# A change to a kernel

A Trainium2 kernel in Tile for eight cores. Each change is traced through the code before it is run; then its result is given, and at the end why.

## The inputs

From the reference program:

~~~python
kernel_name = 'mk_recurrent_d1_jaxref_r8_78caa7'
~~~

The reference program's inputs, by name, type and shape, before any split over the cores:

~~~text
L0_attn_hidden_states: bfloat16 [2, 1024, 512]
L0_attn_in_proj_w: bfloat16 [10304, 512]
L0_attn_conv_weight: bfloat16 [6144, 4]
L0_attn_conv_bias: bfloat16 [6144]
L0_attn_dt_bias: bfloat16 [64]
L0_attn_A_log: bfloat16 [64]
L0_attn_D: bfloat16 [64]
L0_attn_norm_weight: bfloat16 [4096]
L0_attn_out_proj_w: bfloat16 [512, 4096]
L0_ffn_lora_A: bfloat16 [8, 16, 512]
L0_ffn_lora_B: bfloat16 [8, 512, 16]
L0_ffn_W: bfloat16 [512, 512]
L0_ffn_bias: bfloat16 [512]
L0_ffn_lora_weights: bfloat16 [8]
~~~

## The kernel

This version passes the check below.

~~~python
from contextlib import ExitStack
import concourse.bass as bass
from concourse import mybir
from concourse.kernels.custom_comms.mesh import (
    tile_mesh_allgather_device,
    tile_mesh_reducescatter_device,
)
dt = mybir.dt
ALU = mybir.AluOpType
AF = mybir.ActivationFunctionType
BF = dt.bfloat16
F32 = dt.float32
ALL = ("core_a", "core_b", "hbm")
RG = [list(range(8))]
B, L, DM = 2, 1024, 512
NBLK, CPB, Q = 4, 4, 128
LOG_FLOOR = -87.0
NEG = -30000.0
def input_shard_spec():
    return {
        "L0_attn_dt_bias": (ALL,),
        "L0_attn_A_log": (ALL,),
        "L0_attn_D": (ALL,),
        "L0_attn_norm_weight": (ALL,),
        "L0_attn_out_proj_w": (None, ALL),
        "L0_ffn_lora_B": (None, ALL, None),
        "L0_ffn_W": (ALL, None),
        "L0_ffn_bias": (ALL,),
    }
def kernel(tc, ins, outs):
    nc = tc.nc
    V, S, G, T = nc.vector, nc.scalar, nc.gpsimd, nc.tensor
    X = ins["L0_attn_hidden_states"]
    W = ins["L0_attn_in_proj_w"]
    CW, CB_ = ins["L0_attn_conv_weight"], ins["L0_attn_conv_bias"]
    out = outs[0]
    pid = nc.partition_id()
    ET = mybir.EngineType
    with ExitStack() as es:
        cp = es.enter_context(tc.sbuf_pool(name="const", bufs=1))
        wp = es.enter_context(tc.sbuf_pool(name="work", bufs=2))
        kp = es.enter_context(tc.sbuf_pool(name="chunk", bufs=3))
        pmm = es.enter_context(tc.psum_pool(name="pmm", bufs=4))
        psm = es.enter_context(tc.psum_pool(name="psm", bufs=1))
        py = es.enter_context(tc.psum_pool(name="py", bufs=1))
        pos = es.enter_context(tc.psum_pool(name="pos", bufs=1))
        pto = es.enter_context(tc.psum_pool(name="pto", bufs=1))
        xs = [cp.tile([128, CPB, DM], BF, name=f"xs{n}") for n in range(NBLK)]
        xT = [cp.tile([128, CPB * 4, Q], BF, name=f"xT{n}") for n in range(NBLK)]
        wT = {nm: cp.tile([128, 4, r], BF, name=f"wT{nm}") for nm, r in (("c", 128), ("b", 128), ("x", 512), ("z", 512))}
        hb = cp.tile([128, 6, 2, 3 + L], BF, name="hb")
        Gt = cp.tile([128, 16, 128], BF, name="Gt")
        R = cp.tile([128, 8, CPB, 128], BF, name="R")
        ones = cp.tile([128, 128], BF, name="ones")
        mh = cp.tile([128, 4], F32, name="mh")
        eps = cp.tile([128, 1], F32, name="eps")
        sq = cp.tile([128, 512], BF, name="sq")
        w0 = cp.tile([128, 4], F32, name="w0")
        ident = cp.tile([128, 128], BF, name="ident")
        triu = cp.tile([128, 128], BF, name="triu")
        tril = cp.tile([128, 128], BF, name="tril")
        diag = cp.tile([128, 4, 3, 128], BF, name="diag")
        gm = cp.tile([128, 63], BF, name="gm")
        wdf = cp.tile([128, 4, 72], BF, name="wdf")
        Aneg = cp.tile([128, 8], F32, name="Aneg")
        woT = cp.tile([128, 4, DM], BF, name="woT")
        xcol = cp.tile([128, 16, 64], BF, name="xcol")
        Sst = [cp.tile([128, 512], BF, name=f"Sst{i}") for i in range(2)]
        blk = [dict() for _ in range(NBLK)]
        ck = [dict() for _ in range(16)]
        def load_x(n, c0, c1, eng):
            b, hf = divmod(n, 2)
            eng.dma_start(out=xs[n][:, c0:c1],
                          in_=X[b, hf * 512 + c0 * 128:hf * 512 + c1 * 128, :].rearrange("(c p) d -> p c d", p=128))
        def load_wT(nm, off, rows):
            nc.sync.dma_start_transpose(wT[nm][:], W[bass.ds(pid * rows + off, rows), :])
        def small(name, shape, src, eng):
            t = cp.tile(shape, BF, name=name)
            eng.dma_start(out=t[:], in_=src)
            return t
        bc128 = lambda k, w: ins[k][:].unsqueeze(0).broadcast_to([128, w])
        def pool_diag():
            for bk in range(4):
                G.tensor_tensor(out=diag[:, bk], in0=ident[:].unsqueeze(1).broadcast_to([128, 3, 128]),
                                in1=cwx[:, bk, 1:4].unsqueeze(2).broadcast_to([128, 3, 128]), op=ALU.mult)
        def pool_mask():
            G.affine_select(out=gm[:], in_=ones[:, 0:63], compare_op=ALU.is_ge, fill=0.0, base=-2,
                            pattern=[[-2, 63]], channel_multiplier=1)
            for cmp, fill, base, pat, cm in (
                    (ALU.is_ge, 0.0, 0, [[0, 8], [1, 128]], -2),
                    (ALU.is_ge, 0.0, 1, [[0, 8], [-1, 128]], 2),
                    (ALU.not_equal, 1.0, -64, [[-1, 8], [0, 128]], 1),
                    (ALU.not_equal, 1.0, -72, [[-1, 8], [0, 128]], 1)):
                G.affine_select(out=R[:, :, 0, :], in_=R[:, :, 0, :], compare_op=cmp, fill=fill, base=base, pattern=pat, channel_multiplier=cm)
        def prep_small_weights():
            lbT = cp.tile([128, 64], BF, name="lbT")
            pl = psm.tile([128, 512], BF, name="psm")
            T.transpose(pl[:, 0:64], lbs[:].rearrange("o n r -> o (n r)"), ident[0:64, 0:64])
            S.copy(out=lbT[:], in_=pl[:, 0:64])
            pw = pmm.tile([128, 512], F32, name="pmm")
            pwv = pw[:, 0:288].rearrange("p (k o) -> p k o", k=4)
            for k in range(4):
                ks = slice(k * 128, (k + 1) * 128)
                T.matmul(pwv[:, k, 8:72], lhsT=wf_n[:, ks], rhs=ident[0:64, 0:64], start=True, stop=False)
                T.matmul(pwv[:, k, 8:72], lhsT=la_n[:, ks], rhs=lbT[:], start=False, stop=True)
                T.matmul(pwv[:, k, 0:8], lhsT=wdt_n[:, ks], rhs=ident[0:8, 0:8], start=True, stop=True)
            S.copy(out=wdf[:], in_=pwv)
        def ln_stats(n, cs):
            w = len(cs)
            st = wp.tile([128, w, 6], F32, name=f"st{w}")
            mv = wp.tile([128, w, 2], F32, name=f"mv{w}")
            rs = wp.tile([128, w], F32, name=f"rs{w}")
            for i, c in enumerate(cs):
                V.bn_stats(out=st[:, i], in_=xs[n][:, c])
            for i, c in enumerate(cs):
                V.bn_aggr(out=mv[:, i], in_=st[:, i])
            if n < 2:
                S.activation(out=rs[:], in_=mv[:, :, 1], func=AF.Ln, bias=eps[:])
                S.activation(out=rs[:], in_=rs[:], func=AF.Exp, scale=-0.5)
            else:
                V.tensor_scalar(out=rs[:], in0=mv[:, :, 1], scalar1=1e-5, scalar2=None, op0=ALU.add)
                G.tensor_tensor(out=rs[:], in0=rs[:], in1=mh[:, 0:w], op=ALU.pow)
            return n, cs, mv, rs
        def ln_norm(n, cs, mv, rs, only):
            for i, c in enumerate(cs):
                if i in only:
                    V.tensor_scalar(out=xs[n][:, c], in0=xs[n][:, c], scalar1=mv[:, i, 0:1], scalar2=rs[:, i:i + 1],
                                    op0=ALU.subtract, op1=ALU.mult)
        def ln_apply(n, cs, mv, rs, only=range(4)):
            ln_norm(n, cs, mv, rs, only)
            c0, c1 = cs[0], cs[-1] + 1
            nc.sync.dma_start_transpose(xT[n][:, c0 * 4:c1 * 4], xs[n][:, c0:c1].rearrange("p c d -> p (c d)"))
        def xTk(n, k):
            return xT[n][:].rearrange("p (c k) t -> p c k t", k=4)[:, :, k, :]
        def dtffn(n):
            d = blk[n]
            d["v"] = cp.tile([128, CPB, 8], F32, name=f"dtv{n}")
            d["fpre"] = cp.tile([128, CPB, 64], F32, name=f"fpre{n}")
            p = psm.tile([128, 512], F32, name="psm")
            pv = p[:, 0:288].rearrange("p (c o) -> p c o", c=CPB)
            for c in range(CPB):
                for k in range(4):
                    T.matmul(pv[:, c, :], lhsT=xT[n][:, c * 4 + k, :], rhs=wdf[:, k, :], start=(k == 0), stop=(k == 3))
            V.tensor_tensor(out=d["v"][:], in0=pv[:, :, 0:8],
                            in1=dtb[:].unsqueeze(1).broadcast_to([128, CPB, 8]), op=ALU.add)
            V.tensor_tensor(out=d["fpre"][:], in0=pv[:, :, 8:72],
                            in1=fb[:].unsqueeze(1).broadcast_to([128, CPB, 64]), op=ALU.add)
        def nle():
            S.preload_act_table_set("natural_log_exp_and_others")
        def D_neg(n):
            d = blk[n]
            d["na"] = na = cp.tile([128, CPB, 8], F32, name=f"dtna{n}")
            V.scalar_tensor_tensor(out=na[:], in0=d["v"][:], scalar=-1.0, in1=d["v"][:], op0=ALU.mult, op1=ALU.min)
        def D_chain(n, mid=()):
            mid = list(mid)
            step = lambda: mid and mid.pop(0)()
            d = blk[n]
            mk = lambda nm, t=F32: cp.tile([128, CPB, 8], t, name=f"{nm}{n}")
            v, na = d["v"], d["na"]
            S.activation(out=na[:], in_=na[:], func=AF.Exp)
            S.activation(out=na[:], in_=na[:], func=AF.Ln, bias=1.0)
            step()
            d["dt"] = dtp = mk("dtp")
            V.scalar_tensor_tensor(out=dtp[:], in0=v[:], scalar=0.0, in1=na[:], op0=ALU.max, op1=ALU.add)
            step()
            da = mk("da")
            V.tensor_tensor(out=da[:], in0=dtp[:], in1=Aneg[:].unsqueeze(1).broadcast_to([128, CPB, 8]), op=ALU.mult)
            V.tensor_scalar(out=da[:], in0=da[:], scalar1=LOG_FLOOR, scalar2=None, op0=ALU.max)
            step()
            d["dah"] = dah = cp.tile([128, 2, CPB, 8], BF, name=f"dah{n}")
            V.tensor_copy(out=dah[:, 0], in_=da[:])
            V.tensor_tensor(out=dah[:, 1], in0=da[:], in1=dah[:, 0], op=ALU.subtract)
            d["ldt"] = ldt = mk("ldt")
            V.tensor_scalar(out=ldt[:], in0=dtp[:], scalar1=1e-18, scalar2=None, op0=ALU.max)
        def D_ldt(n):
            S.activation(out=blk[n]["ldt"][:], in_=blk[n]["ldt"][:], func=AF.Ln)
        def D_cums(n):
            d = blk[n]
            p = psm.tile([128, 512], F32, name="psm")
            dah = d["dah"]
            W8 = CPB * 8
            for i, m in enumerate((triu, tril, ones)):
                for j in range(2):
                    T.matmul(p[:, i * W8:(i + 1) * W8], lhsT=m[:], rhs=dah[:, j].rearrange("p c h -> p (c h)"),
                             start=(j == 0), stop=(j == 1))
            cv = p[:, 0:W8].rearrange("p (c h) -> p c h", c=CPB)
            gs = Gt[:, n * CPB:(n + 1) * CPB]
            q = d["ldt"]
            V.scalar_tensor_tensor(out=q[:], in0=cv, scalar=-1.0, in1=q[:], op0=ALU.mult, op1=ALU.add)
            V.tensor_scalar(out=gs[:, :, 96:104], in0=cv, scalar1=-1.0, scalar2=None, op0=ALU.mult)
            V.scalar_tensor_tensor(out=gs[:, :, 104:112], in0=cv, scalar=-1.0, in1=gs[:, :, 96:104],
                                   op0=ALU.mult, op1=ALU.subtract)
            V.tensor_copy(out=gs[:, :, 64:72], in_=q[:])
            V.tensor_tensor(out=gs[:, :, 72:80], in0=q[:], in1=gs[:, :, 64:72], op=ALU.subtract)
            d["ewd"] = ewd = cp.tile([128, 3, CPB, 8], F32, name=f"ewd{n}")
            S.activation(out=ewd[:].rearrange("p a c h -> p (a c h)"), in_=p[:, 0:3 * W8], func=AF.Exp)
            d["wdt"] = wdt = cp.tile([128, CPB, 8], BF, name=f"wdt{n}")
            V.tensor_tensor(out=wdt[:], in0=ewd[:, 1], in1=d["dt"][:], op=ALU.mult)
            d["dec"] = dec = cp.tile([128, CPB, 8], BF, name=f"dec{n}")
            V.tensor_copy(out=dec[:], in_=ewd[:, 2])
        def segT(n):
            d = blk[n]
            p = psm.tile([128, CPB, 128], BF, name="psm")
            for c in range(CPB):
                T.transpose(p[:, c, :], Gt[:, n * CPB + c, :], ident[:])
            d["ls"] = ls = wp.tile([128, CPB, 128], BF, name="ls")
            V.tensor_copy(out=ls[:], in_=p[:])
            for i in range(2):
                nc.sync.dma_start(out=R[80 + i:81 + i], in_=ls[96 + 8 * i:104 + 8 * i])
            d["Lm"] = wp.tile([128, CPB, 8, 128], BF, name="Lm")
        def seg(n, q):
            d = blk[n]
            c, i = divmod(q, 2)
            p = pmm.tile([128, 512], F32, name="pmm")
            T.matmul(p[:].rearrange("p (h t) -> p h t", h=4), lhsT=d["ls"][0:82, c, :], rhs=R[0:82, i * 4:(i + 1) * 4, c, :],
                     start=True, stop=True)
            S.activation(out=d["Lm"][:, c, i * 4:(i + 1) * 4, :].rearrange("p h t -> p (h t)"), in_=p[:], func=AF.Exp)
        def inproj(n, i, eng=None):
            b, base = n // 2, (n % 2) * 512
            nm, col = ("x", i) if i < 4 else (("b", 0) if i == 4 else ("c", 0))
            p = pmm.tile([128, 512], F32, name="pmm")
            for k in range(4):
                T.matmul(p[:].rearrange("p (c t) -> p c t", c=CPB), lhsT=wT[nm][:, k, col * 128:(col + 1) * 128],
                         rhs=xTk(n, k), start=(k == 0), stop=(k == 3))
            o = hb[:, i, b, 3 + base:3 + base + 512]
            if eng is V:
                V.tensor_copy(out=o, in_=p[:])
            else:
                S.copy(out=o, in_=p[:])
        def tap0(n, bk):
            b, base = n // 2, (n % 2) * 512
            if "h0" not in blk[n]:
                blk[n]["h0"] = wp.tile([128, 4, 512], BF, name="h0")
            if n == 1:
                S.activation(out=blk[n]["h0"][:, bk], in_=hb[:, bk, b, base:base + 512], func=AF.Identity,
                             scale=w0[:, bk:bk + 1], bias=cbx[:, bk:bk + 1])
            else:
                V.tensor_scalar(out=blk[n]["h0"][:, bk], in0=hb[:, bk, b, base:base + 512], scalar1=cwx[:, bk, 0:1],
                                scalar2=cbx[:, bk:bk + 1], op0=ALU.mult, op1=ALU.add)
        def convbc(n, i, ks=range(4)):
            b, base = n // 2, (n % 2) * 512
            w, bias = (cwB, cbB) if i == 4 else (cwC, cbC)
            if 0 in ks:
                blk[n][f"cv{i}"] = wp.tile([128, 512], F32, name=f"cacc{i}")
            a = blk[n][f"cv{i}"]
            for k in ks:
                src = hb[:, i, b, base + k:base + k + 512]
                if k == 0:
                    V.tensor_scalar(out=a[:], in0=src, scalar1=w[:, 0:1], scalar2=bias[:], op0=ALU.mult, op1=ALU.add)
                else:
                    V.scalar_tensor_tensor(out=a[:], in0=src, scalar=w[:, k:k + 1], in1=a[:], op0=ALU.mult, op1=ALU.add)
        def silubc(n):
            d = blk[n]
            for i, nm in ((4, "Bch"), (5, "Cch")):
                d[nm] = t = wp.tile([128, CPB, 128], BF, name=nm)
                S.activation(out=t[:].rearrange("p c t -> p (c t)"), in_=d[f"cv{i}"][:], func=AF.Silu)
            d["g"] = g = wp.tile([128, CPB, 64], BF, name="g")
            S.activation(out=g[:], in_=d["fpre"][:], func=AF.Silu)
        def btok(n):
            d = blk[n]
            p = psm.tile([128, CPB, 128], BF, name="psm")
            for c in range(CPB):
                T.transpose(p[:, c, :], d["Bch"][:, c, :], ident[:])
            d["Btok"] = t = wp.tile([128, CPB, 128], BF, name="Btok")
            V.tensor_copy(out=t[:], in_=p[:])
        ph = lambda ap: ap.rearrange("s (p h) -> s p h", h=8)
        bc = lambda ap: ap.unsqueeze(1).broadcast_to([128, 64, 8])
        def convx(i):
            n, c = divmod(i, CPB)
            b, base = n // 2, (n % 2) * 512
            p = pmm.tile([128, 512], F32, name="pmm")
            pv = p[:].rearrange("s (p h) -> s h p", h=8)
            o = base + c * 128
            for bk in range(4):
                for k in range(4):
                    lt = blk[n]["h0"][:, bk, c * 128:(c + 1) * 128] if k == 0 else hb[:, bk, b, o + k:o + k + 128]
                    T.matmul(pv[:, 2 * bk:2 * bk + 2, :], lhsT=lt, rhs=ident[:] if k == 0 else diag[:, bk, k - 1, :],
                             start=(k == 0), stop=(k == 3))
            ck[i]["x"] = x = kp.tile([128, 512], BF, name="xc")
            S.activation(out=x[:], in_=p[:], func=AF.Silu)
        def zproj(i):
            n, c = divmod(i, CPB)
            p = pmm.tile([128, 512], F32, name="pmm")
            for k in range(4):
                T.matmul(p[:], lhsT=xT[n][:, c * 4 + k, :], rhs=wT["z"][:, k, :], start=(k == 0), stop=(k == 3))
            ck[i]["sz"] = sz = kp.tile([128, 512], BF, name="sz")
            S.activation(out=sz[:], in_=p[:], func=AF.Silu)
        def xD(i):
            e = ck[i]
            e["xD"] = y = kp.tile([128, 512], BF, name="xD")
            G.tensor_tensor(out=ph(y[:]), in0=ph(e["x"][:]), in1=bc(Db[:]), op=ALU.mult)
        def xw(i):
            n, c = divmod(i, CPB)
            if n % 2 == 1 and c == CPB - 1:
                return
            e = ck[i]
            e["xw"] = y = kp.tile([128, 512], BF, name="xw")
            G.tensor_tensor(out=ph(y[:]), in0=ph(e["x"][:]), in1=bc(blk[n]["wdt"][:, c, :]), op=ALU.mult)
        def cb(i):
            n, c = divmod(i, CPB)
            d, e = blk[n], ck[i]
            p = psm.tile([128, 512], F32, name="psm")
            T.matmul(p[:, 0:128], lhsT=d["Bch"][:, c, :], rhs=d["Cch"][:, c, :], start=True, stop=True)
            cbm = kp.tile([128, 128], BF, name="cbm")
            V.tensor_tensor(out=cbm[:], in0=p[:, 0:128], in1=triu[:], op=ALU.mult)
            M = d["Lm"][:, c]
            V.tensor_tensor(out=M, in0=M, in1=cbm[:].unsqueeze(1).broadcast_to([128, 8, 128]), op=ALU.mult)
        def yoff(i):
            n, c = divmod(i, CPB)
            e = ck[i]
            if n % 2 == 0 and c == 0:
                e["t2"] = e["xD"]
                return
            p = pos.tile([128, 512], F32, name="pos")
            T.matmul(p[:], lhsT=blk[n]["Cch"][:, c, :], rhs=Sst[n // 2][:], start=True, stop=True)
            t1 = kp.tile([128, 512], BF, name="t1")
            V.tensor_tensor(out=ph(t1[:]), in0=ph(p[:]), in1=bc(blk[n]["ewd"][:, 0, c, :]), op=ALU.mult)
            if not (n % 2 == 1 and c == CPB - 1):
                e["sd"] = sd = kp.tile([128, 512], BF, name="sd")
            e["t2"] = t = kp.tile([128, 512], BF, name="t2")
            (V if i == 15 else G).tensor_tensor(out=t[:], in0=t1[:], in1=e["xD"][:], op=ALU.add)
        def sdec(i):
            n, c = divmod(i, CPB)
            if "sd" in ck[i]:
                V.tensor_tensor(out=ph(ck[i]["sd"][:]), in0=ph(Sst[n // 2][:]), in1=bc(blk[n]["dec"][:, c, :]), op=ALU.mult)
        def state(i):
            n, c = divmod(i, CPB)
            e = ck[i]
            St = Sst[n // 2]
            if n % 2 == 1 and c == CPB - 1:
                return
            p = pos.tile([128, 512], F32, name="pos")
            T.matmul(p[:], lhsT=blk[n]["Btok"][:, c, :], rhs=e["xw"][:], start=True, stop=True)
            if n % 2 == 0 and c == 0:
                V.tensor_copy(out=St[:], in_=p[:])
            else:
                V.tensor_tensor(out=St[:], in0=p[:], in1=e["sd"][:], op=ALU.add)
        def ydiag(i):
            n, c = divmod(i, CPB)
            e = ck[i]
            p = py.tile([128, 512], F32, name="py")
            pv = ph(p[:])
            xv = ph(e["x"][:])
            for h in range(8):
                T.matmul(pv[:, :, h], lhsT=blk[n]["Lm"][:, c, h, :], rhs=xv[:, :, h], start=True, stop=True)
            e["p"] = pv
        def ysum(i):
            e = ck[i]
            pv = e["p"]
            e["y"] = y = kp.tile([128, 512], BF, name="y")
            V.tensor_tensor(out=y[:].rearrange("s (h p) -> s p h", h=8), in0=pv, in1=ph(e["t2"][:]), op=ALU.add)
            e["yz"] = yz = kp.tile([128, 512], BF, name="yz")
            V.tensor_tensor(out=yz[:], in0=y[:], in1=e["sz"][:], op=ALU.mult)
        def ynormA(i):
            e = ck[i]
            e["ss"] = ss = kp.tile([128, 1], F32, name="ss")
            S.activation(out=sq[:], in_=e["y"][:], func=AF.Square, accum_out=ss[:])
        def ynormB(i):
            e = ck[i]
            ss = e["ss"]
            V.tensor_scalar(out=ss[:], in0=ss[:], scalar1=1.0 / 512, scalar2=1e-5, op0=ALU.mult, op1=ALU.add)
            e["rr"] = rr = kp.tile([128, 1], F32, name="rr")
            G.tensor_tensor(out=rr[:], in0=ss[:], in1=mh[:, 0:1], op=ALU.pow)
        def yT(i, act):
            e = ck[i]
            p = pto.tile([128, 4, 128], BF, name="pto")
            for k in range(4):
                T.transpose(p[:, k, :], e["yz"][:, k * 128:(k + 1) * 128], ident[:])
            e["yT"] = t = kp.tile([128, 4, 128], BF, name="yT")
            if act:
                S.copy(out=t[:], in_=p[:])
            else:
                V.tensor_copy(out=t[:], in_=p[:])
        def outp(i):
            e = ck[i]
            p = (pto if i < 14 else pmm).tile([128, 512], F32, name="pto" if i < 14 else "pmm")
            for k in range(4):
                T.matmul(p[:], lhsT=e["yT"][:, k, :], rhs=woT[:, k, :], start=(k == 0), stop=(k == 3))
            j, o = piece_of[i]
            if o == 0:
                po_t[j] = wp.tile([128, len(pieces[j]), DM], BF, name="po")
            S.activation(out=po_t[j][:, o, :], in_=p[:], func=AF.Copy, scale=e["rr"][:])
        pieces = [range(0, 4), range(4, 8), range(8, 12), range(12, 15), range(15, 16)]
        piece_of = {}
        for j, r in enumerate(pieces):
            for i in r:
                piece_of[i] = (j, i - r[0])
        po_t = {}
        xch = {}
        def rscat(j):
            r = pieces[j]
            xch[j] = s = cp.tile([128, len(r), 64], BF, name=f"rsout{j}")
            tile_mesh_reducescatter_device(tc, s[:], po_t[j][:], "R p c (S f) -> S p c f", sizes={"S": 8}, replica_groups=RG)
        def gate(j):
            r = pieces[j]
            w = len(r)
            n, c0 = divmod(r[0], CPB)
            xch[j, "o"] = o = cp.tile([128, w, 64], BF, name=f"o{j}")
            V.tensor_tensor(out=o[:], in0=xch[j][:], in1=blk[n]["g"][:, c0:c0 + w], op=ALU.mult)
            V.tensor_tensor(out=o[:], in0=o[:], in1=xcol[:, r[0]:r[0] + w, :], op=ALU.add)
        def gather(j):
            r = pieces[j]
            w = len(r)
            n, c0 = divmod(r[0], CPB)
            f = wp.tile([128, w, 8, 64], BF, name="f")
            tile_mesh_allgather_device(tc, f[:], xch[j, "o"][:], "R p c f -> S p c R f", replica_groups=RG)
            b, t0 = n // 2, (n % 2) * 512 + c0 * 128
            nc.sync.dma_start(out=out[b, t0:t0 + w * 128, :].rearrange("(c p) d -> p c d", p=128),
                              in_=f[:].rearrange("p c r f -> p c (r f)"))
        start = tc.manual_schedule(engines={ET.PE, ET.Activation, ET.Pool, ET.SP, ET.DVE})
        start.__enter__()
        load_x(0, 0, 2, nc.sync)
        load_x(0, 2, 4, nc.sync)
        load_wT("c", 9216, 128)
        load_wT("b", 8192, 128)
        load_wT("x", 4096, 512)
        load_x(1, 0, 4, nc.sync)
        lb_n = small("lb_n", [64, 8, 16], ins["L0_ffn_lora_B"][:, :, :].rearrange("n o r -> o n r"), S)
        lw_b = small("lw_b", [64, 8], ins["L0_ffn_lora_weights"][:].unsqueeze(0).broadcast_to([64, 8]), S)
        wf_n = small("wf_n", [64, DM], ins["L0_ffn_W"][:, :], S)
        nle()
        la_n = small("la_n", [128, DM], ins["L0_ffn_lora_A"][:, :, :].rearrange("n r d -> (n r) d"), S)
        wdt_n = small("wdt_n", [8, DM], W[bass.ds(pid * 8 + 10240, 8), :], S)
        cwC = small("cwC", [128, 4], CW[bass.ds(pid * 128 + 5120, 128), :], G)
        cbC = small("cbC", [128, 1], CB_[bass.ds(pid * 128 + 5120, 128)].unsqueeze(1), G)
        cwB = small("cwB", [128, 4], CW[bass.ds(pid * 128 + 4096, 128), :], G)
        V.memset(ones[:], 1.0)
        V.memset(sq[:], 0.0)
        V.memset(mh[:], -0.5)
        V.memset(eps[:], 1e-5)
        V.memset(hb[:, :, :, 0:3], 0.0)
        V.memset(R[:, :, 0, :], NEG)
        V.memset(Gt[:].rearrange("p c k -> p (c k)").bitcast(dt.uint32), 0)
        V.memset(Gt[:, :, 80:82], -1.0)
        G.affine_select(out=ident[:], in_=ones[:], compare_op=ALU.is_equal, fill=0.0, base=0,
                        pattern=[[-1, 128]], channel_multiplier=1)
        cbB = small("cbB", [128, 1], CB_[bass.ds(pid * 128 + 4096, 128)].unsqueeze(1), G)
        cwx = small("cwx", [128, 4, 4], CW[bass.ds(pid * 512, 512), :].rearrange("(b p) k -> p b k", p=128), G)
        G.affine_select(out=triu[:], in_=ones[:], compare_op=ALU.is_ge, fill=0.0, base=0,
                        pattern=[[1, 128]], channel_multiplier=-1)
        G.affine_select(out=tril[:], in_=ones[:], compare_op=ALU.is_gt, fill=0.0, base=0,
                        pattern=[[-1, 128]], channel_multiplier=1)
        pool_mask()
        cbx = small("cbx", [128, 4], CB_[bass.ds(pid * 512, 512)].rearrange("(b p) -> p b", p=128), G)
        pool_diag()
        a = ln_stats(0, (0, 1))
        b_ = ln_stats(0, (2, 3))
        dtb = small("dtb", [128, 8], bc128("L0_attn_dt_bias", 8), S)
        alog = small("alog", [128, 8], bc128("L0_attn_A_log", 8), S)
        fb = small("fb", [128, 64], bc128("L0_ffn_bias", 64), S)
        ln_apply(*a)
        ln_apply(*b_)
        load_x(2, 0, 4, nc.sync)
        load_wT("z", 0, 512)
        lbs = cp.tile([64, 8, 16], BF, name="lbs")
        V.scalar_tensor_tensor(out=lbs[:], in0=lb_n[:], scalar=2.0,
                               in1=lw_b[:].unsqueeze(2).broadcast_to([64, 8, 16]), op0=ALU.mult, op1=ALU.mult)
        for q in range(18):
            pwarm = pto.tile([128, 512], F32, name="pto") if q == 0 else pwarm
            T.matmul(pwarm[:], lhsT=ones[:], rhs=sq[:], start=True, stop=True)
        prep_small_weights()
        V.tensor_copy(out=Gt[:, :, 0:63], in_=gm[:].unsqueeze(1).broadcast_to([128, 16, 63]))
        V.tensor_scalar(out=Aneg[:], in0=alog[:], scalar1=80.0, scalar2=None, op0=ALU.min)
        S.activation(out=Aneg[:], in_=Aneg[:], func=AF.Exp)
        l1 = ln_stats(1, (0, 1, 2, 3))
        V.tensor_scalar(out=Aneg[:], in0=Aneg[:], scalar1=-1.0, scalar2=None, op0=ALU.mult)
        dtffn(0)
        D_neg(0)
        D_chain(0, [lambda: ln_norm(*l1, (0, 1)), lambda: ln_norm(*l1, (2,)), lambda: ln_apply(*l1, (3,))])
        inproj(0, 5)
        D_ldt(0)
        for c in range(1, CPB):
            V.tensor_copy(out=R[:, :, c, :], in_=R[:, :, 0, :])
        D_cums(0)
        inproj(0, 4)
        segT(0)
        nc.sync.dma_start_transpose(woT[:], ins["L0_attn_out_proj_w"][:, :])
        nw = small("nw", [128, 4], ins["L0_attn_norm_weight"][:].rearrange("(b p) -> p b", p=128), nc.sync)
        Db = small("Db", [128, 8], bc128("L0_attn_D", 8), nc.sync)
        load_x(3, 0, 4, nc.sync)
        G.tensor_tensor(out=woT[:], in0=woT[:], in1=nw[:].unsqueeze(2).broadcast_to([128, 4, 512]), op=ALU.mult)
        inproj(0, 0)
        convbc(0, 5)
        inproj(0, 1)
        inproj(0, 2)
        dtffn(1)
        D_neg(1)
        inproj(0, 3)
        D_chain(1, [lambda: convbc(0, 4, (0,)), lambda: convbc(0, 4, (1,)), lambda: convbc(0, 4, (2,))])
        for b in range(2):
            nc.sync.dma_start(out=xcol[:, b * 8:(b + 1) * 8, :],
                              in_=X[b, :, bass.ds(pid * 64, 64)].rearrange("(c p) o -> p c o", p=128))
        seg(0, 0)
        D_ldt(1)
        seg(0, 1)
        for bk in range(4):
            tap0(0, bk)
        inproj(1, 5)
        D_cums(1)
        convbc(0, 4, (3,))
        seg(0, 2)
        seg(0, 3)
        inproj(1, 4)
        V.tensor_copy(out=w0[:], in_=cwx[:, :, 0])
        l2 = ln_stats(2, (0, 1, 2, 3))
        l3 = ln_stats(3, (0, 1, 2, 3))
        seg(0, 4)
        seg(0, 5)
        inproj(1, 0)
        seg(0, 6)
        seg(0, 7)
        inproj(1, 1)
        inproj(1, 2)
        ln_apply(*l2)
        start.__exit__(None, None, None)
        es.enter_context(tc.manual_schedule(engines={ET.PE, ET.Activation, ET.Pool, ET.SP, ET.DVE}))
        fill = {0: [], 1: [(2, 5)], 2: [(2, 4)], 3: [(2, 0), (2, 1)], 4: [(2, 2)], 5: [(2, 3)], 6: [(3, 5)],
                7: [(3, 4), (3, 0)], 8: [(3, 1)], 9: [(3, 2)], 10: [(3, 3)]}
        bcw = ([(5, (0, 1, 2))], [(5, (3,)), (4, (0, 1))], [(4, (2, 3))], [])
        sg = []
        for s in range(16):
            n, c = divmod(s, CPB)
            i, j, k = s, s - 1, s - 2
            A = i < 16
            Bc = 0 <= j < 16
            Cc = 0 <= k < 16
            nx = n + 1 if A and n + 1 < NBLK else None
            nd = n + 2 if A and n + 2 < NBLK else None
            fl = fill.get(s, [])
            ex = nx is not None and c == 3
            pop = lambda m: [sg.pop(0)() for _ in range(min(m, len(sg)))]
            late = c == 0 and A and n
            if Bc:
                yoff(j)
            pop(1)
            if Cc:
                yT(k, act=not ex)
                ynormB(k)
            if Bc:
                ydiag(j)
            pop(1)
            if s == 0:
                convx(0)
                zproj(0)
                silubc(0)
                xw(0)
                xD(0)
                inproj(1, 3)
            if A:
                cb(i)
            if nx:
                for q in bcw[c]:
                    convbc(nx, *q)
            for jj, r in enumerate(pieces):
                if k == r[-1] + 2:
                    gate(jj)
            if Bc:
                sdec(j)
                state(j)
            pop(1)
            if s == 0:
                btok(0)
            if late:
                outp(k)
                pop(8)
                for q in fl:
                    inproj(*q)
                btok(n)
            if s == 15:
                zproj(i)
            if A and s:
                convx(i)
                xw(i)
                xD(i)
            for jj, r in enumerate(pieces):
                if k == r[-1] + 1:
                    rscat(jj)
                if k == r[-1] + 2:
                    gather(jj)
            if nx and c == 2:
                segT(nx)
            if A and ex:
                zproj(i)
                nle()
                sg = [(lambda q=q, nx=nx: seg(nx, q)) for q in range(8)]
            if ex and nd:
                D_neg(nd)
                D_chain(nd)
            if Bc:
                ysum(j)
            pop(1)
            if Cc and not late:
                outp(k)
            pop(1)
            if A and not ex and 0 < s < 15:
                zproj(i)
            if Bc:
                ynormA(j)
            if nd and c == 2:
                dtffn(nd)
            if ex and nd:
                D_ldt(nd)
            if not late:
                for q in fl[:1]:
                    inproj(*q, eng=V if ex else None)
            if ex:
                pop(2)
            if ex and nd:
                D_cums(nd)
            if not late:
                for q in fl[1:]:
                    inproj(*q, eng=V if ex else None)
            if ex:
                pop(1)
            if nx and c:
                for q in ((), (0, 1), (2, 3), ())[c]:
                    tap0(nx, q)
            if nx and c == 2:
                silubc(nx)
            if s == 0:
                mr = cp.tile([128, 4], F32, name="mr")
                V.scalar_tensor_tensor(out=mr[:], in0=l3[2][:, :, 0], scalar=-1.0, in1=l3[3][:], op0=ALU.mult, op1=ALU.mult)
            if s == 1:
                for q in range(4):
                    S.activation(out=xs[3][:, q], in_=xs[3][:, q], func=AF.Identity, scale=l3[3][:, q:q + 1], bias=mr[:, q:q + 1])
                ln_apply(*l3, only=())
        yoff(15)
        ydiag(15)
        yT(14, act=True)
        ynormB(14)
        ysum(15)
        outp(14)
        rscat(3)
        yT(15, act=False)
        ynormA(15)
        ynormB(15)
        outp(15)
        rscat(4)
        gate(3)
        gather(3)
        gate(4)
        gather(4)
~~~

## The check

Each version is built for the chip and then run in the instruction-level simulator with its race detector on. The run must end, and the outputs must be finite and agree with the reference within bounds. A version can fail by a data race, a semaphore race, a deadlock, NaN or inf, wrong values, a read of memory that it has not written, or a refusal by the build. The simulator fills memory that was never written with NaN and refuses most reads of bytes that still belong to an earlier tile. Tile gives a tile its slot at its first write; tiles of one tag take their slots in the order in which the code first writes them, while other ready work may be reordered; a deadlock over slots is found when the kernel is built. The race detector takes semaphore waits and drains, with what follows from them, as order. Queue order serves between TensorE's matmuls and transposes, except in the row-tile case below; on another engine it does not order a compute instruction's write after an earlier compute instruction's read, whatever the distance. It also counts as data races, when nothing orders them, two engines on one PSUM bank and 32-partition quadrant, reads included; two matmuls from different row tiles of one tiling mode into one bank and quadrant; and two Pool instructions in which different Q7 cores both read or both write the same 16 partitions, the cores being counted from each operand's start partition. A wait on an engine's compute instruction covers its earlier compute instructions. Most reads of SBUF or PSUM bytes last written under another tensor's name are refused, padding included.

## Change 1, to the kernel above

~~~diff
--- before.py
+++ after.py
@@ -1,10 +1,7 @@
 from contextlib import ExitStack
 import concourse.bass as bass
 from concourse import mybir
-from concourse.kernels.custom_comms.mesh import (
-    tile_mesh_allgather_device,
-    tile_mesh_reducescatter_device,
-)
+from concourse.kernels.custom_comms.mesh import tile_mesh_einops_device
 dt = mybir.dt
 ALU = mybir.AluOpType
 AF = mybir.ActivationFunctionType
@@ -387,10 +384,11 @@
                 piece_of[i] = (j, i - r[0])
         po_t = {}
         xch = {}
-        def rscat(j):
+        def rscat(j, stream=None):
             r = pieces[j]
             xch[j] = s = cp.tile([128, len(r), 64], BF, name=f"rsout{j}")
-            tile_mesh_reducescatter_device(tc, s[:], po_t[j][:], "R p c (S f) -> S p c f", sizes={"S": 8}, replica_groups=RG)
+            tile_mesh_einops_device(tc, s[:], po_t[j][:], reduce="R p c (S f) -> S p c f", op=ALU.add, sizes={"S": 8},
+                                    replica_groups=RG, stream=stream)
         def gate(j):
             r = pieces[j]
             w = len(r)
@@ -398,12 +396,12 @@
             xch[j, "o"] = o = cp.tile([128, w, 64], BF, name=f"o{j}")
             V.tensor_tensor(out=o[:], in0=xch[j][:], in1=blk[n]["g"][:, c0:c0 + w], op=ALU.mult)
             V.tensor_tensor(out=o[:], in0=o[:], in1=xcol[:, r[0]:r[0] + w, :], op=ALU.add)
-        def gather(j):
+        def gather(j, stream=None):
             r = pieces[j]
             w = len(r)
             n, c0 = divmod(r[0], CPB)
             f = wp.tile([128, w, 8, 64], BF, name="f")
-            tile_mesh_allgather_device(tc, f[:], xch[j, "o"][:], "R p c f -> S p c R f", replica_groups=RG)
+            tile_mesh_einops_device(tc, f[:], xch[j, "o"][:], repeat="R p c f -> S p c R f", replica_groups=RG, stream=stream)
             b, t0 = n // 2, (n % 2) * 512 + c0 * 128
             nc.sync.dma_start(out=out[b, t0:t0 + w * 128, :].rearrange("(c p) d -> p c d", p=128),
                               in_=f[:].rearrange("p c r f -> p c (r f)"))
@@ -496,11 +494,11 @@
         for bk in range(4):
             tap0(0, bk)
         inproj(1, 5)
-        D_cums(1)
         convbc(0, 4, (3,))
         seg(0, 2)
         seg(0, 3)
         inproj(1, 4)
+        D_cums(1)
         V.tensor_copy(out=w0[:], in_=cwx[:, :, 0])
         l2 = ln_stats(2, (0, 1, 2, 3))
         l3 = ln_stats(3, (0, 1, 2, 3))
@@ -548,18 +546,15 @@
                 inproj(1, 3)
             if A:
                 cb(i)
+                if s == 0:
+                    btok(0)
             if nx:
                 for q in bcw[c]:
                     convbc(nx, *q)
-            for jj, r in enumerate(pieces):
-                if k == r[-1] + 2:
-                    gate(jj)
             if Bc:
                 sdec(j)
                 state(j)
             pop(1)
-            if s == 0:
-                btok(0)
             if late:
                 outp(k)
                 pop(8)
@@ -575,7 +570,7 @@
             for jj, r in enumerate(pieces):
                 if k == r[-1] + 1:
                     rscat(jj)
-                if k == r[-1] + 2:
+                if k == r[-1] + 3:
                     gather(jj)
             if nx and c == 2:
                 segT(nx)
@@ -596,6 +591,9 @@
                 zproj(i)
             if Bc:
                 ynormA(j)
+            for jj, r in enumerate(pieces):
+                if k == r[-1] + 2:
+                    gate(jj)
             if nd and c == 2:
                 dtffn(nd)
             if ex and nd:
@@ -617,26 +615,26 @@
                     tap0(nx, q)
             if nx and c == 2:
                 silubc(nx)
-            if s == 0:
-                mr = cp.tile([128, 4], F32, name="mr")
-                V.scalar_tensor_tensor(out=mr[:], in0=l3[2][:, :, 0], scalar=-1.0, in1=l3[3][:], op0=ALU.mult, op1=ALU.mult)
-            if s == 1:
-                for q in range(4):
-                    S.activation(out=xs[3][:, q], in_=xs[3][:, q], func=AF.Identity, scale=l3[3][:, q:q + 1], bias=mr[:, q:q + 1])
+            if s in (1, 2):
+                for q in (2 * s - 2, 2 * s - 1):
+                    G.tensor_scalar(out=xs[3][:, q], in0=xs[3][:, q], scalar1=l3[2][:, q, 0:1], scalar2=l3[3][:, q:q + 1],
+                                    op0=ALU.subtract, op1=ALU.mult)
+            if s == 2:
                 ln_apply(*l3, only=())
         yoff(15)
         ydiag(15)
+        gather(2)
         yT(14, act=True)
         ynormB(14)
         ysum(15)
+        ynormA(15)
         outp(14)
+        ynormB(15)
         rscat(3)
         yT(15, act=False)
-        ynormA(15)
-        ynormB(15)
         outp(15)
-        rscat(4)
+        rscat(4, stream=1)
         gate(3)
         gather(3)
         gate(4)
-        gather(4)
+        gather(4, stream=1)
~~~

### Trace

1. The diff, in order.
 - Import: two collective helpers become `tile_mesh_einops_device`.
 - `rscat`, `gather`: call the new helper with `reduce=`/`repeat=` and an optional `stream`; same `rsout`, `po`, `f`, `o` tiles.
 - Prologue: `D_cums(1)` moves behind `inproj(1, 4)`; tag `psm` (1 slot), `Gt`, `ewd1`, `wdt1`, `dec1`.
 - Loop: `btok(0)` moves to right after `cb(0)`; tags `psm`, `Btok`.
 - Loop: `gate(jj)` moves from before `sdec`/`state` to after `ynormA(j)`; reads `blk[n]["g"]` (tag `g` in `work`, 2 slots), `xch`, `xcol`.
 - Loop: `gather` is issued at `k == r[-1] + 3` instead of `+ 2`.
 - Normalisation of `xs[3]`: four ScalarE activations with `mr` become four Pool `tensor_scalar` at s=1 and s=2, with the transpose at s=2.
 - Tail: `gather(2)` is added; `ynormA(15)` and `ynormB(15)` move earlier; `rscat(4)` and `gather(4)` take stream 1.

2. Collective helpers. The einops strings are unchanged, and `op=ALU.add` with `sizes={"S": 8}` names the former reduction. The helper's body and the meaning of `stream` are left out, so nothing is concluded from them.

3. `D_cums(1)`. Does the single `psm` slot change order? The `psm` tile before it is `dtffn(1)`, the next is `cb(0)`. Between them only `seg`, `inproj` and `convbc` run, with tags `pmm` and `cacc4`. The readers of `Gt` rows 4 to 7, `segT(1)` at s=2, and of `wdt1` stay later. It closes.

4. `btok(0)`. Its transposes read `Bch`, written by `silubc(0)`, which the code issues before `cb(0)` at s=0. `psm` is released by the `cbm` product on VectorE, and the copy into `Btok` follows it. First use is `state(0)` at s=1. Nothing is read early.

5. `xs[3]` on Pool. Input is bf16 SBUF; scalars are `mv[:, q, 0:1]` and `rs[:, q:q+1]`, both [128,1] fp32 in SBUF, so no PSUM operand reaches Pool. At s=1 q is 2*1-2=0 and 1; at s=2 q is 2 and 3. All four columns are done before `ln_apply(*l3, only=())` transposes. `mv4` and `rs4` have two slots, used by blocks 1, 2, 3, and no later tile takes block 3's. The first readers of `xT[3]` are `dtffn(3)` and `inproj(3, 5)` at s=6. It closes.

6. Gather indices, with k=s-2. Piece 0: rscat at k=4 (s=6), gate at k=5 (s=7), gather at k=6 (s=8). Piece 1: s=10, 11, 12. Piece 2: s=14, 15, and s=16, outside `range(16)`; the added `gather(2)` covers it. Each `xch[j, "o"]` is written a trip before it is read. Every piece is gathered once.

7. Tag `g`. `d["g"] = g = wp.tile([128, CPB, 64], BF, name="g")` sits in `silubc`, with bufs=2. The first writes are: `silubc(0)` at s=0, `silubc(1)` at the end of s=2, `silubc(2)` at the end of s=6, `silubc(3)` at the end of s=10. So g(2) reuses g(0)'s slot. The only reader of g(0) is `gate(0)`, at s=7. The ScalarE Silu that writes g(2) therefore has to wait for `gate(0)`, a VectorE instruction one trip later.

8. Question: is anything on VectorE in front of `gate(0)` dependent on ScalarE work behind that Silu? The schedule in force is `tc.manual_schedule(engines={ET.PE, ET.Activation, ET.Pool, ET.SP, ET.DVE})`, entered for the rest of the kernel, so each of these engines keeps the code's order. The Trainium skill's PSUM page says ScalarE and VectorE queues are strict FIFO, so neither engine steps over a blocked instruction.

9. The earlier position, at s=7: VectorE meets `yoff(6)`, the `yT(5)` copy (act is False because `ex` holds), `ynormB(5)`, `cb(7)`, an empty `bcw[3]`, then `gate(0)`. `ynormB(5)` reads `ss` from `ynormA(5)`, issued in s=6 ahead of `silubc(2)`. `pto` is freed by `outp(4)`, also ahead of it. So the old place had no return edge, which accounts for the passing version with two slots.

10. The new position, at s=7 with n=1, c=3: nx=2 and nd=3, so `ex and nd` holds. The code now issues, in order: `yoff`, `yT`, `ydiag`, `cb`, `sdec`, `state`, `convx(7)`, `zproj(7)`, `nle()`, `D_neg(3)`, `D_chain(3)`, `ysum(6)`, `outp(5)`, `ynormA(6)`, and only then `gate(0)`.

11. Inside `D_chain(3)`: `S.activation(out=na[:], in_=na[:], func=AF.Exp)`, then the Ln on ScalarE, then `V.scalar_tensor_tensor(out=dtp[:], in0=v[:], scalar=0.0, in1=na[:], ...)` on VectorE. The VectorE line needs `na` from ScalarE. Those activations stand behind g(2)'s Silu of s=6 in the ScalarE order.

12. The cycle: g(2)'s Silu waits for the release of g(0) by `gate(0)`; `gate(0)` stands behind the `dtp` instruction on VectorE; `dtp` waits for the Exp and Ln on ScalarE; these stand behind g(2)'s Silu. Could a third slot break it? `wp` has `bufs=2` and g(1) is still live until `gate(1)` at s=11, so neither slot is free. The cycle holds for any timing.

13. Piece 1, for comparison: g(3) at s=10 needs `gate(1)` at s=11. There nx=3 and nd=None, so no `D_chain` lies between; `ysum(10)` reads `sz` from `zproj(10)`, issued in s=10 before `silubc(3)`. No cycle arises there; the fault is tied to s=7.

14. Tail. `ynormA(15)` follows `ysum(15)`, which writes `y`; `ynormB(15)` follows `ynormA(15)`; `outp(15)` still comes after the `rr` write. `gate(3)` and `gate(4)` follow their rscats. These lines close.

15. Weighing. The reordering of `psm`, the Pool normalisation and the gather indices close; the helper's `stream` stays unseen. The moved `gate(0)` forms a cycle between the ScalarE and VectorE orders through the two slots of `g`, independent of timing, and a slot deadlock is found at the build, ahead of any run. The forecast is a deadlock.

Verdict before the run: it deadlocks (chance of passing: 4 in 100).

### Result

The version deadlocked.

~~~text
concourse.bass_interp.DeadlockException: Deadlock detected!
Tile g_1290 (needed by I-1291, InstActivation from kernel.py::255) is waiting for a slot of tag 'g' (without tag= or offset=, a tile's tag is its name) of pool 'work' (bufs=2); all of that tag's slots are held by g_604, g_823.
Tile pmm_1392 (needed by I-1393, InstMatmult from kernel.py::220) is waiting for a slot of tag 'pmm' (without tag= or offset=, a tile's tag is its name) of pool 'pmm' (bufs=4); all of that tag's slots are held by pmm_1327, pmm_1348, pmm_1374, pmm_1383.
If the tiles on a line above must be live at the same time, raise bufs= for their tag or give some of them another tag.
Core 0, ins I-1345, InstActivation from kernel.py::277 deadlocked waiting for instruction I-1291, InstActivation from kernel.py::255 to start in instruction I-1345
Core 0, ins I-1347, InstTensorTensor from kernel.py::288 deadlocked waiting for instruction I-1345, InstActivation from kernel.py::277 to complete in instruction I-1347
Core 0, ins I-1354, InstActivation from kernel.py::284 deadlocked waiting for instruction I-1345, InstActivation from kernel.py::277 to start in instruction I-1354
Core 0, ins I-1355, InstLoadActFuncSet from kernel.py::146 deadlocked waiting for instruction I-1354, InstActivation from kernel.py::284 to start in instruction I-1355
Core 0, ins I-1358, InstActivation from kernel.py::157 deadlocked waiting for instruction I-1355, InstLoadActFuncSet from kernel.py::146 to start in instruction I-1358
Core 0, ins I-1359, InstActivation from kernel.py::158 deadlocked waiting for instruction I-1358, InstActivation from kernel.py::157 to complete in instruction I-1359
Core 0, ins I-1361, InstTensorScalarPtr from kernel.py::161 deadlocked waiting for instruction I-1359, InstActivation from kernel.py::158 to complete in instruction I-1361
[cut]
~~~

## Trying a fix

Step 12 found it: g_1290, needed by I-1291, waits on g_604 and g_823; I-1361 is `dtp`, stuck behind I-1359. The `pmm` line follows from stalled ScalarE evacuations. With the two slots of `g` and the rest of the order kept, `gate(0)` must precede `D_chain(3)` on VectorE; moving it there needs no additional slot.

~~~diff
--- before.py
+++ after.py
@@ -579,4 +579,7 @@
                 nle()
                 sg = [(lambda q=q, nx=nx: seg(nx, q)) for q in range(8)]
+            for jj, r in enumerate(pieces):
+                if k == r[-1] + 2:
+                    gate(jj)
             if ex and nd:
                 D_neg(nd)
@@ -592,7 +595,4 @@
             if Bc:
                 ynormA(j)
-            for jj, r in enumerate(pieces):
-                if k == r[-1] + 2:
-                    gate(jj)
             if nd and c == 2:
                 dtffn(nd)
~~~

At s=7 `gate(0)` follows only `sdec(6)` and `state(6)` of the moved-over work; `xw(6)` comes from `convx(6)`, ahead of the blocked Silu, so no return edge remains. Gates 1 and 2 stay after their scatters and before their gathers. No tile is added. The unseen helper's streams, overlapping in the tail, are the main risk that the build deadlock may have hidden. Chance of passing: 84 in 100.

The patched version passed the check.

The run confirms that `gate(0)` ahead of `D_chain(3)` removes the deadlock; the patched version was not run on a chip. The patch cures the fault and adds no slot. It gives up part of the change: `gate` stays behind `sdec` and `state`, but no longer behind `ynormA`. Separate `g` tiles per block would be another place to mend. That the `pmm` line follows from stalled evacuations is a guess at left-out lines.

## Why change 1 failed

The rule is in the code and the message: a manual order per engine, plus a slot whose release stands behind work that waits for the slot's next writer. Before the change `gate(0)` stood ahead of `D_chain(3)` on VectorE, so the same two slots of `g` sufficed. The closing link, `gate(0)` behind `dtp`, is not among the printed lines and comes from the code.

On a chip. The build stops while the instructions are being ordered, so no program exists and nothing reaches a chip.

The trace in hindsight. The forecast was right. Steps 7 to 12 decided it, above all step 11. Step 12 does not answer its own question, and its next words suggest a no: a third slot for the tag `g` would break the cycle, since g(2) would take it without waiting for `gate(0)`. With the two slots of the code the cycle stands as traced.

Step 3 is false in "Between them only `seg`, `inproj` and `convbc` run": between the `psm` tiles of `dtffn(1)` and `cb(0)` also stand `D_neg(1)`, `D_chain(1)`, `tap0`, `ln_stats`, `convx(0)`, `zproj(0)` and more. None of them takes `psm` except the moved `D_cums(1)`, so its conclusion stands.

Step 6 is false in "Each `xch[j, "o"]` is written a trip before it is read": for pieces 3 and 4 `gate` stands directly before `gather` in the tail. The write still comes before the read, so nothing in the verdict changes.

Step 2 left the helper and `stream` open because their bodies are not printed. The patched version passes with them unchanged, which settles that doubt for the simulator.

To carry over. When a change under a manual schedule moves the last reader of a rotating tile later, find the write that reuses its slot and check whether anything now ahead of the reader on its engine waits for work queued behind that write.
